# A change to a kernel

A Trainium2 kernel in raw Bass. Each change is traced through the code before it is run; then its result is given, and at the end why.

## The inputs

From the reference program:

~~~python
kernel_name = 'mk_hybrid_d1_jaxref_r8_5f1b7d'
~~~

The reference program's inputs, by name, type and shape:

~~~text
L0_attn_a_x: float32 [8, 512, 128]
L0_attn_a_w_qkv: float32 [128, 384]
L0_attn_a_b_qkv: float32 [384]
L0_attn_a_w_out: float32 [128, 128]
L0_attn_a_b_out: float32 [128]
L0_attn_a_ln_g: float32 [128]
L0_attn_a_ln_b: float32 [128]
L0_attn_b_Wq: float32 [128, 128]
L0_attn_b_Wk: float32 [128, 128]
L0_attn_b_Wv: float32 [128, 128]
L0_attn_b_Wo: float32 [128, 128]
L0_ffn_Wr: float32 [8, 128]
L0_ffn_br: float32 [8]
L0_ffn_W1: float32 [8, 512, 128]
L0_ffn_b1: float32 [8, 512]
L0_ffn_W2: float32 [8, 128, 512]
L0_ffn_b2: float32 [8, 128]
L0_ffn_ln_w: float32 [128]
L0_ffn_ln_b: float32 [128]
~~~

## The kernel

This version passes the check below. Parts that the changes do not touch are left out, as marked.

~~~python
from contextlib import ExitStack
import concourse.bass as bass
import concourse.mybir as mybir
from concourse.alu_op_type import AluOpType as ALU
F32 = mybir.dt.float32
F32R = mybir.dt.float32r
BF16 = mybir.dt.bfloat16
U32 = mybir.dt.uint32
ACT = mybir.ActivationFunctionType
AX = mybir.AxisListType
P = 128
B, L, D = 8, 512, 128
T = L // P
NH, HD = 16, 8
HS = 32
NG = NH // 4
E, F = 8, 512
FT = F // P
J = E * FT
# ... lines 20 to 31 left out
def build(nc, x, out, w):
    ctx = ExitStack()
    with ctx:
        def sb(name, shape, dt=F32):
            return ctx.enter_context(nc.sbuf_tensor(name, shape, dt))
        S = {}
        def sem(name, per):
            S[name] = ctx.enter_context(nc.semaphore(name))
            PER[name] = per
        def wait(eng, name, n, k):
            v = at(name, n, k)
            if not isinstance(v, int) or v > 0:
                eng.wait_ge(S[name], v)
# ... lines 45 to 47 left out
        head_mask = sb("head_mask", [P, P])
# ... lines 49 to 56 left out
        pick = sb("pick", [2 * E, E, P], F32R)
# ... lines 58 to 60 left out
        b2 = sb("b2", [2 * E, D])
        wsh, wsl = sb("wsh", [P, 2, NG * P], F32R), sb("wsl", [P, 2, NG * P], F32R)
        wvh, wvl = sb("wvh", [P, D], F32R), sb("wvl", [P, D], F32R)
        wo = sb("wo", [P, D])
        wqkv = sb("wqkv", [P, 3 * D])
        wout = sb("wout", [P, D])
        wrh, wrl = sb("wrh", [P, E], F32R), sb("wrl", [P, E], F32R)
        bkv = sb("bkv", [P, 2 * D])
        bout = sb("bout", [P, D])
        lnw, lnb = sb("lnw", [P, D]), sb("lnb", [P, D])
        br = sb("br", [P, E])
        cols = sb("cols", [P, 3])
        x0, xa, nrm = sb("x0", [P, T, D]), sb("xa", [P, T, D]), sb("nrm", [P, T, D])
        x1, x2, x3 = sb("x1", [P, T, D]), sb("x2", [P, T, D]), sb("x3", [P, T, D])
        h = [sb("h1", [P, T, D]), sb("h3", [P, T, D])]
        z = sb("z", [P, T, D])
        hh = [sb("hh0", [P, L], F32R), sb("hh1", [P, L], F32R)]
        hl = [sb("hl0", [P, L], F32R), sb("hl1", [P, L], F32R)]
        xnT = sb("xnT", [P, L])
        qT = sb("qT", [P, L])
        kv = sb("kv", [P, T, 2 * D])
        sm = sb("sm", [P, P])
        smx = sb("smx", [P, 4])
        cwT = [sb("cwT0", [2 * E, L], F32R), sb("cwT1", [2 * E, L], F32R)]
        mix = sb("mix", [P, E, L])
# ... lines 86 to 92 left out
        stack = [[parts[:, (2 * g + s) * L:(2 * g + s + 1) * L] for s in range(2)] for g in range(NG)]
        stack_low = [parts[:, (8 + s) * L:(9 + s) * L] for s in range(2)]
        V = sb("V", [P, T, NH, HS])
        hmax = sb("hmax", [P, NG, 4, T])
# ... lines 97 to 100 left out
        o = sb("o", [P, T, D])
        LNS = ["la", "lb", "l1", "l2", "l3", "z1", "z2"]
# ... lines 103 to 113 left out
        bank = [ctx.enter_context(nc.psum_tensor(f"bank{k}", [P, L], F32)) for k in range(8)]
        PV, MISC = bank[6], bank[7]
# ... lines 116 to 119 left out
        sem("x_loaded", 16)
# ... lines 121 to 135 left out
        sem("weighted_done", E)
# ... lines 137 to 141 left out
            sem(f"x{2 * int(s) - 1}_biased", 1)
        for t in "123":
            sem(f"t{t}_turned", 1)
            sem(f"t{t}_high", 1)
            sem(f"t{t}_low", 1)
        for r in "12":
            sem(f"r{r}_logits", 1)
            sem(f"r{r}_pick", 10)
            sem(f"r{r}_ratio", 1)
            sem(f"r{r}_share", 9)
# ... lines 152 to 158 stand in the diff
        sem("kv_done", 2)
        sem("kv_biased", 2)
        sem("q_done", 1)
        sem("q_biased", 1)
        sem("ktv_done", 1)
        sem("ktv_max", 2)
        sem("ktv_exp", 1)
        sem("ktv_soft", 2)
        sem("lin_mixed", 1)
        sem("lin_copied", 1)
        sem("lin_out", 1)
        sem("x1_done", 1)
        sem("stack_mm", 2 * NG)
        sem("stack_low", 2 * NG)
        sem("stack_done", 2 * NG)
# ... lines 174 to 177 left out
        sem("max_spread", 2 * NG)
        sem("max_turned", NG)
        sem("max_in_q", NG)
        sem("pair_mm", 3 * NH)
        sem("exp_done", 3 * NH)
        sem("pv_done", NG)
        sem("pv_copied", NG)
        sem("pv_turned", NG)
        sem("inv_done", NG)
        sem("o_normed", NG)
# ... lines 188 to 190 left out
        sem("x3_done", 1)
# ... lines 192 to 201 left out
        def _(sp):
            def load(name, dst, src):
                sp.dma_start(dst, src).then_inc(S["ld_" + name], 16)
            sp.dma_start(x0[:, :, :], x_tiles[0]).then_inc(S["x_loaded"], 16)
# ... lines 206 to 208 left out
            load("bq", cols[:, 2:3], w["bqkv"][0:D].rearrange("(p a) -> p a", a=1))
            load("bkv", bkv[:, :], w["bqkv"][D:3 * D].partition_broadcast(P))
            load("bout", bout[:, :], w["bout"].partition_broadcast(P))
            load("wout", wout[:, :], w["wout"])
            load("w1", mix[:, :, :], w["w1"].rearrange("p (e n) -> p e n", e=E))
# ... lines 214 to 225 left out
            def body(i, second, more):
                if more:
                    wait(sp, "x1_done", i, 1)
                    sp.dma_start(x0[:, :, :], x_tiles[i + 1]).then_inc(S["x_loaded"], 16)
                if second:
# ... lines 231 to 235 left out
        def _(gp):
            consts = [0]
            def const(ins):
                ins.then_inc(S["pool_const"], 1)
# ... lines 240 to 246 left out
            const(nc.gpsimd.memset(head_mask[:, :], 0.0))
            hm = head_mask[:, :].rearrange("p (h e) -> p h e", e=HD)
# ... lines 249 to 268 left out
            for half in range(2):
                pk = (xnT, qT)[half]
# ... lines 271 to 277 left out
            def rstd(k, n, eps):
# ... lines 279 to 281 left out
                nc.gpsimd.tensor_scalar(ve[:, :], mv[:, :, 1], eps, None, ALU.add).then_inc(S[k + "_vareps"], 1)
# ... lines 283 to 287 left out
            def moe_sum(n, e):
                wait(gp, "weighted_done", n, e + 1)
                if e > 1:
                    wait(gp, "summed", n, e - 1)
                nc.gpsimd.tensor_tensor(acc[:, :], acc[:, :], weighted[e % 2], ALU.add).then_inc(S["summed"], 1)
            def bias_x(s, xt, n):
                k = ("l1", "l3")[s]
                wait(gp, k + "_normed", n, T)
                nc.gpsimd.tensor_tensor(xt[:, :, :], xt[:, :, :], lnb[:, None, :].to_broadcast([P, T, D]),
                                        ALU.add).then_inc(S[f"x{2 * s + 1}_biased"], 1)
            def linear_1(n):
                rstd("la", n, 1e-5)
                wait(gp, "la_normed", n, T)
                nc.gpsimd.tensor_tensor(x0[:, :, :], x0[:, :, :], xa[:, :, :], ALU.add).then_inc(S["x0_sums"], 1)
            def linear_1b(n):
                rstd("lb", n, 1e-5)
                wait(gp, "x0_sums", n, 1)
                nc.gpsimd.tensor_tensor(x0[:, :, :], x0[:, :, :], bout[:, None, :].to_broadcast([P, T, D]),
                                        ALU.add).then_inc(S["x0_sums"], 1)
# ... lines 307 to 309 left out
                router(1, n)
            gp.wait_ge(S["ld_bout"], 16)
            wait(gp, "z_stored", 0, 16)
            linear_1(0)
            linear_1b(0)
            linear_2(0)
            def body(i, second, more):
                if not (isinstance(i, int) and i == B):
                    n1 = 2 * i - 1 if second else 0
                    for e in range(1, E):
# ... lines 320 to 325 stand in the diff
                    rstd("l3", i - 1, 1e-5)
                    bias_x(1, x3, i - 1)
                    router(2, i - 1)
                if second:
                    n2 = 2 * i if not (isinstance(i, int) and i == B) else 2 * i - 1
                    last = isinstance(i, int) and i == B
                    for e in range(1, E):
                        if e == 1 and not last:
                            rstd("z1", i, 1e-12)
                            rstd("l2", i, 1e-5)
                        if e == 2 and more:
                            linear_1(i + 1)
                        if e == 3 and more:
                            linear_1b(i + 1)
                        moe_sum(n2, e)
                    if last:
                        rstd("z2", i - 1, 1e-12)
                        return
                else:
                    rstd("z1", i, 1e-12)
                    rstd("l2", i, 1e-5)
                    linear_1(i + 1)
                    linear_1b(i + 1)
                if second:
                    rstd("z2", i - 1, 1e-12)
                if more:
                    linear_2(i + 1)
            every_iteration(gp, body)
        @block.scalar
        def _(ac):
            def act(out_, in_, fn, name, **kw):
                return nc.scalar.activation(out_, in_, fn, **kw).then_inc(S[name], 1)
            def high_part(t, slot, n):
                wait(ac, f"t{t}_turned", n, 1)
                act(hh[slot][:, :], MISC[:, :], ACT.Copy, f"t{t}_high")
# ... lines 361 to 369 stand in the diff
                nc.scalar.activation(g32[j % RG], bank[j % 4][:, :], ACT.Gelu, bias=b1[:, j:j + 1])
                wait(ac, "down_done", n, j - RG + 1)
                act(gh[j % RG], bank[j % 4][:, :], ACT.Gelu, "gelu_done", bias=b1[:, j:j + 1])
            def moe(n, beside):
# ... lines 374 to 382 stand in the diff
                wait(ac, "ktv_max", n, 2)
                act(sm[:, :], sm[:, :], ACT.Exp, "ktv_exp", bias=smx[:, 0:1], accum_out=smx[:, 1:2])
                wait(ac, "lin_mixed", n, 1)
                act(xnT[:, :], MISC[:, :], ACT.Copy, "lin_copied")
# ... lines 387 to 398 stand in the diff
            def body(i, second, more):
                last = isinstance(i, int) and i == B
# ... lines 401 to 425 stand in the diff
                    if last:
# ... lines 427 to 433 stand in the diff
                    wait(ac, "stack_done", i, u - 1)
                    act(stack_low[u % 2], bank[u % 6][:, :], ACT.Copy, "stack_low", scale=low_rows[:, s:s + 1])
                wait(ac, "v_mm", i, 1)
                act(V[:, :, :, 0:HD], MISC[:, :].rearrange("p (t h d) -> p t h d", t=T, d=HD), ACT.Copy, "v_done")
                if more:
                    linear_2(i + 1)
                for s in range(NH + LAG):
                    if s >= LAG:
                        hd = s - LAG
                        if hd >= RP:
                            wait(ac, "pv_done", i, (hd - RP) // 4 + 1)
                        pr = work[:, (hd % RP) * PW:(hd % RP + 1) * PW]
                        for u, (lo, hi) in enumerate(((0, 512), (512, 1024), (1024, 1280))):
                            wait(ac, "pair_mm", i, 3 * hd + u + 1)
                            act(pr[:, lo:hi], bank[3 + u][:, 0:hi - lo], ACT.Exp, "exp_done", scale=SCALE)
                    if more:
                        if s == 4:
# ... lines 451 to 457 stand in the diff
                        wait(ac, "pv_done", i, g + 1)
                        wait(ac, "pv_turned", i, g)
                        act(oT[:, :], PV[:, :], ACT.Copy, "pv_copied")
                wait(ac, "pv_done", i, NG)
                wait(ac, "pv_turned", i, NG - 1)
                act(oT[:, :], PV[:, :], ACT.Copy, "pv_copied")
                wait(ac, "o_turned", i, 1)
                act(oT[:, :], MISC[:, :], ACT.Copy, "o_copied")
            every_iteration(ac, body)
        @block.vector
        def _(ve):
            def stats(k, src, n, ready=None):
                st, mv, _, _ = ln[k]
                for t in range(T):
                    if ready is not None:
                        ready(t)
                    nc.vector.bn_stats(st[:, t, :], src[:, t, :]).then_inc(S[k + "_stats"], 1)
                wait(ve, k + "_stats", n, T)
                settle(ve)
                for t in range(T):
                    nc.vector.bn_aggr(mv[:, t, :], st[:, t, :]).then_inc(S[k + "_moments"], 1)
            def norm(k, dst, src, n):
                st, mv, _, rs = ln[k]
                wait(ve, k + "_rstd", n, 1)
                for t in range(T):
                    nc.vector.tensor_scalar(dst[:, t, :], src[:, t, :], mv[:, t, 0:1], rs[:, t:t + 1],
                                            ALU.subtract, ALU.mult).then_inc(S[k + "_normed"], 1)
# ... lines 485 to 490 left out
            def low_part(t, slot, n):
                wait(ve, f"t{t}_high", n, 1)
                nc.vector.tensor_tensor(hl[slot][:, :], MISC[:, :], hh[slot][:, :].bitcast(F32),
                                        ALU.subtract).then_inc(S[f"t{t}_low"], 1)
            def router_1(r, n):
                k = f"r{r}_pick"
                wait(ve, f"r{r}_logits", n, 1)
                nc.vector.tensor_tensor(lg[:, :, :], MISC[:, 0:T * E].rearrange("p (t e) -> p t e", e=E),
                                        br[:, None, :].to_broadcast([P, T, E]), ALU.add).then_inc(S[k], 1)
# ... lines 500 to 507 left out
            def router_2(r, n):
# ... lines 509 to 512 left out
                nc.vector.tensor_scalar(one_more[:, :], ratio[:, :], 1.0, None, ALU.add).then_inc(S[k], 1)
# ... lines 514 to 522 left out
                                        share[:, :, :, None].to_broadcast([P, T, 2, E]),
                                        ALU.mult).then_inc(S[k], 1)
                wait(ve, k, n, 6)
                nc.vector.tensor_tensor(cw[:, :, :], chosen[:, :, 0, :], chosen[:, :, 1, :], ALU.add).then_inc(S[k], 1)
                wait(ve, k, n, 7)
                nc.vector.tensor_copy(cwp[:, :, 0:E].bitcast(F32R), cw[:, :, :]).then_inc(S[k], 1)
                wait(ve, k, n, 8)
                nc.vector.tensor_tensor(cwp[:, :, E:2 * E], cw[:, :, :], cwp[:, :, 0:E], ALU.subtract).then_inc(S[k], 1)
            def moe_split(n, j):
                wait(ve, "gelu_done", n, j + 1)
# ... lines 533 to 553 stand in the diff
                nc.vector.tensor_tensor(z[:, :, :], MISC[:, :].rearrange("p (t d) -> p t d", t=T), h[s - 1][:, :, :],
                                        ALU.add).then_inc(S[f"z{s}_resid"], 1)
                wait(ve, f"z{s}_resid", n, 1)
                stats(f"z{s}", z, n)
            def end_moe_2(s, n, xin, dst):
                norm(f"z{s}", z, z, n)
                wait(ve, f"z{s}_normed", n, T)
                nc.vector.tensor_tensor(z[:, :, :], z[:, :, :], lnw[:, None, :].to_broadcast([P, T, D]),
                                        ALU.mult).then_inc(S[f"z{s}_affine"], 1)
                wait(ve, f"z{s}_affine", n, 1)
                wait(ve, f"x{2 * s - 1}_biased", n, 1)
                nc.vector.tensor_tensor(dst[:, :, :], z[:, :, :], xin[:, :, :], ALU.add).then_inc(S[f"z{s}_affine"], 1)
            def linear_1a(n):
                wait(ve, "x_loaded", n, 16)
                stats("la", x0, n)
                norm("la", xa, x0, n)
            def linear_1b(n):
                stats("lb", xa, n, lambda t: wait(ve, "la_normed", n, t + 1))
                norm("lb", nrm, xa, n)
# ... lines 573 to 583 stand in the diff
                wait(ve, "ktv_exp", n, 1)
                nc.vector.reciprocal(smx[:, 2:3], smx[:, 1:2]).then_inc(S["ktv_soft"], 1)
                wait(ve, "ktv_soft", n, 1)
                nc.vector.tensor_scalar(sm[:, :], sm[:, :], smx[:, 2:3], None, ALU.mult).then_inc(S["ktv_soft"], 1)
            def linear_2b(n):
                wait(ve, "lin_out", n, 1)
                wait(ve, "x0_sums", n, 2)
                nc.vector.tensor_tensor(x1[:, :, :], MISC[:, :].rearrange("p (t d) -> p t d", t=T), x0[:, :, :],
                                        ALU.add).then_inc(S["x1_done"], 1)
                wait(ve, "x1_done", n, 1)
                stats("l1", x1, n)
            split.n = 0
            ve.wait_ge(S["pool_const"], POOL_CONSTS)
            nc.vector.tensor_copy(pick[:, 0:E // 2, :], xnT[0:2 * E, :].rearrange("p (e n) -> p e n", n=P)).then_inc(S["dve_const"], 1)
            nc.vector.tensor_copy(pick[:, E // 2:E, :], qT[0:2 * E, :].rearrange("p (e n) -> p e n", n=P)).then_inc(S["dve_const"], 1)
            split.n = 2
            for k in ("bkv", "wr", "br"):
                ve.wait_ge(S["ld_" + k], 16)
            split(wrh[:, :], wrl[:, :], lg[:, 0, :], None)
            ve.wait_ge(S["dve_const"], split.n)
# ... lines 604 to 609 stand in the diff
            low_part(1, 0, 0)
            router_1(1, 0)
            router_2(1, 0)
            ve.wait_ge(S["ld_w1"], 16)
# ... lines 614 to 619 stand in the diff
            ve.wait_ge(S["w1_split"], 1)
            nc.vector.memset(smx[:, 3:4], 0.0).then_inc(S["w2_split"], 1)
            for k in ("wk", "wq", "wv", "lnw"):
                ve.wait_ge(S["ld_" + k], 16)
            for s in range(2):
                dst = x3[:, :, :].rearrange("p t (g r) -> p (t g) r", r=HS)
                src = x2[:, s, :].rearrange("p (h d) -> p h d", d=HD)
                nc.vector.memset(x3[:, :, :], 0.0).then_inc(S["dve_const"], 1)
                split.n += 1
                ve.wait_ge(S["dve_const"], split.n)
# ... lines 630 to 634 left out
                ve.wait_ge(S["dve_const"], split.n)
            split(wvh[:, :], wvl[:, :], x2[:, 2, :], None)
            ve.wait_ge(S["dve_const"], split.n)
            assert split.n == DVE_CONSTS
            def body(i, second, more):
                last = isinstance(i, int) and i == B
                def beside_1(j):
                    if not second:
                        return
                    if j == 0:
# ... lines 645 to 684 stand in the diff
                    norm("l3", h[1], x3, i - 1)
# ... lines 686 to 694 stand in the diff
                    wait(ve, "z1_affine", i, 2)
                    stats("l2", x2, i)
                    norm("l2", nrm, x2, i)
                    low_part(2, 0, i)
                    linear_1a(i + 1)
                    stats("lb", xa, i + 1, lambda t: wait(ve, "la_normed", i + 1, t + 1))
# ... lines 701 to 706 stand in the diff
                    return
                for u in range(2 * NG):
                    g, s = u // 2, u % 2
                    wait(ve, "stack_low", i, u + 1)
                    nc.vector.scalar_tensor_tensor(
                        out=stack[g][s], in0=bank[u % 6][:, :], scalar=max_rows[:, s:s + 1],
                        in1=stack_low[u % 2].bitcast(F32), op0=ALU.add, op1=ALU.subtract,
                    ).then_inc(S["stack_done"], 1)
                if second:
                    end_moe_1(2, i - 1, ("z1_affine", i, 2))
                if more:
                    linear_2a(i + 1)
                for s in range(NH + LAG):
                    if s < NH:
                        g, j = s // 4, s % 4
                        for k, qt in enumerate((3, 2, 0, 1)):
# ... lines 723 to 727 left out
                            nc.vector.tensor_tensor_reduce(
                                junk[:, k % 2, 0:n_], bank[b_][:, c:c + n_], causal[:, L - n_:L], 1.0, NEG,
                                ALU.add, ALU.max, hmax[:, g, j, qt:qt + 1]).then_inc(S["max_done"], 1)
# ... lines 731 to 739 left out
                    if s >= 5 and (s - 5) % 4 == 0 and (s - 5) // 4 < NG:
                        g = (s - 5) // 4
                        wait(ve, "max_turned", i, g + 1)
                        nc.vector.tensor_tensor(stack[g][1], stack[g][1].bitcast(F32), MISC[:, :],
                                                ALU.subtract).then_inc(S["max_in_q"], 1)
                    if second:
                        if s == 2:
                            end_moe_2(2, i - 1, x3, z)
                    if more:
                        if s == 2:
                            linear_2b(i + 1)
                        if s == 3:
                            norm("l1", h[0], x1, i + 1)
                        if s == 4:
                            low_part(1, 0, i + 1)
                        if s == 5:
# ... lines 756 to 761 stand in the diff
                wait(ve, "wo_done", i, 1)
                nc.vector.tensor_tensor(x3[:, :, :], MISC[:, :].rearrange("p (t d) -> p t d", t=T), x2[:, :, :],
                                        ALU.add).then_inc(S["x3_done"], 1)
            def normalize(i, g):
                wait(ve, "pv_turned", i, g + 1)
                if g > 0:
                    wait(ve, "o_normed", i, g)
                elif True:
                    wait(ve, "o_normed", i, 0)
                src = MISC[:, :].rearrange("p (t j r) -> p t j r", t=T, r=HS)
                nc.vector.reciprocal(inv[:, :, :], src[:, :, :, HD]).then_inc(S["inv_done"], 1)
                wait(ve, "inv_done", i, g + 1)
                nc.vector.tensor_tensor(
                    o[:, :, :].rearrange("p t (g j d) -> p t g j d", g=NG, d=HD)[:, :, g], src[:, :, :, 0:HD],
                    inv[:, :, :, None].to_broadcast([P, T, 4, HD]), ALU.mult).then_inc(S["o_normed"], 1)
# ... lines 777 to 787 stand in the diff
                    ready(t)
                    ins = nc.tensor.transpose(MISC[:, t * P:(t + 1) * P], src[:, t, :], ident[:, :])
                ins.then_inc(S[name], 1)
            def three(dst, ah, al, bh, bl, start=True, stop=True):
                nc.tensor.matmul(dst, ah, bh, start=start, stop=False)
                nc.tensor.matmul(dst, al, bh, start=False, stop=False)
                return nc.tensor.matmul(dst, ah, bl, start=False, stop=stop)
            def moe_up(n, j, slot):
                c = slice(j * P, (j + 1) * P)
                wait(pe, "gelu_done", n, j - 3)
                three(bank[j % 4][:, :], w1h[:, c], w1l[:, c], hh[slot][:, :], hl[slot][:, :]).then_inc(S["up_done"], 1)
            def moe_down(n, j):
                e, f = j // FT, j % FT
                c = slice(j * P, (j + 1) * P)
                wait(pe, "split_done", n, j + 1)
                if f == 0:
                    wait(pe, "weighted_done", n, e - 1)
                three(bank[4 + e % 2][:, :], w2h[:, c], w2l[:, c], gh[j % RG], gl[j % RG],
                      start=f == 0, stop=f == FT - 1).then_inc(S["down_done"], 1)
            def moe(n, slot, beside):
                for j in range(3):
                    moe_up(n, j, slot)
                for j in range(J):
                    moe_down(n, j)
                    if j + 3 < J:
                        moe_up(n, j + 3, slot)
                    beside(j)
            def moe_back(s, n, nmoe):
                misc_free((f"z{s}_resid", n, 1))
                wait(pe, "summed", nmoe, E - 1)
                for t in range(T):
                    c = slice(t * P, (t + 1) * P)
                    nc.tensor.matmul(MISC[:, c], acc[:, c], ident[:, :], start=True, stop=False)
                    ins = nc.tensor.matmul(MISC[:, c], cwT[s - 1][:, c].bitcast(F32), b2[:, :], start=False, stop=True)
                ins.then_inc(S[f"z{s}_back"], 1)
            def router_1(r, slot, t_, n):
                misc_free((f"r{r}_pick", n, 1))
                for t in range(T):
                    c = slice(t * P, (t + 1) * P)
                    ins = three(MISC[:, t * E:(t + 1) * E], hh[slot][:, c], hl[slot][:, c], wrh[:, :], wrl[:, :])
                ins.then_inc(S[f"r{r}_logits"], 1)
            def router_2(r, n):
                misc_free((f"r{r}_cwT", n, 1))
                wait(pe, f"r{r}_share", n, 9)
                for t in range(T):
# ... lines 833 to 859 stand in the diff
                wait(pe, "ktv_soft", n, 2)
                nc.tensor.matmul(MISC[:, :], sm[:, :], qT[:, :], start=True, stop=True).then_inc(S["lin_mixed"], 1)
            def linear_2b(n):
                misc_free(("x1_done", n, 1))
                for t in range(T):
                    c = slice(t * P, (t + 1) * P)
                    ins = nc.tensor.matmul(MISC[:, c], xnT[:, c], wout[:, :], start=True, stop=True)
                ins.then_inc(S["lin_out"], 1)
            pe.wait_ge(S["pool_const"], POOL_CONSTS)
            pe.wait_ge(S["ld_wqkv"], 16)
# ... lines 870 to 875 stand in the diff
            pe.wait_ge(S["dve_const"], 4)
            router_1(1, 0, 1, 0)
            router_2(1, 0)
            for e in range(E):
                spread_mix(1, 0, e)
            for k in ("b2a", "b2b", "wo"):
                pe.wait_ge(S["ld_" + k], 16)
            pe.wait_ge(S["dve_const"], DVE_CONSTS)
# ... lines 884 to 918 stand in the diff
                        wait(pe, "exp_done", i - 1, 3 * NH)
                    moe(2 * i - 1 if second else 0, 0, beside_1)
                else:
                    n = i - 1
                    turn(h[1], lambda t: wait(pe, "l3_normed", n, t + 1), "t3_turned", n, ("t3_low", n, 1))
                    router_1(2, 1, 3, n)
                    router_2(2, n)
                    for e in range(E):
                        spread_mix(2, n, e)
                if second:
                    if last:
                        wait(pe, "max_done", i - 1, 4 * NH)
                        wait(pe, "exp_done", i - 1, 3 * NH)
                    moe(2 * i - 1 if last else 2 * i, 1, beside_2)
                else:
                    moe_back(1, i, 0)
# ... lines 935 to 940 stand in the diff
                nmoe = 2 * i if second else 0
                wait(pe, "gelu_done", nmoe, J)
                wait(pe, "weighted_done", nmoe, E)
                for u in range(2 * NG):
                    g, s = u // 2, u % 2
                    c = slice(g * P, (g + 1) * P)
                    wait(pe, "stack_done", i, u - 5)
                    if u == 0:
                        wait(pe, "t2_low", i, 1)
                    three(bank[u % 6][:, :], wsh[:, s, c], wsl[:, s, c], hh[0][:, :], hl[0][:, :]
                          ).then_inc(S["stack_mm"], 1)
                misc_free(("v_done", i, 1))
                for t in range(T):
                    c = slice(t * P, (t + 1) * P)
                    ins = three(MISC[:, c], hh[0][:, c], hl[0][:, c], wvh[:, :], wvl[:, :])
                ins.then_inc(S["v_mm"], 1)
                if second:
                    moe_back(2, i - 1, 2 * i)
                if more:
                    linear_2a(i + 1)
                for s in range(NH + LAG):
                    if s < NH:
                        g, rows = s // 4, slice((s % 4) * HS, (s % 4 + 1) * HS)
                        if s == 0:
                            wait(pe, "stack_done", i, 2 * NG)
                        for b_, tiles in enumerate(((3,), (2, 0), (1,))):
                            wait(pe, "max_done", i, 4 * (s - 1) + (1, 3, 4)[b_])
                            for qt in tiles:
                                c0 = Q_BANK[qt][1]
                                ins = nc.tensor.matmul(
                                    bank[b_][:, c0:c0 + (qt + 1) * P], stack[g][1][rows, qt * P:(qt + 1) * P],
                                    stack[g][0][rows, 0:(qt + 1) * P], start=True, stop=True)
                            ins.then_inc(S["logit_mm"], 1)
                    if s >= 5 and (s - 5) % 4 == 0 and (s - 5) // 4 < NG:
# ... lines 975 to 977 left out
                    if s >= LAG:
# ... lines 979 to 981 left out
                        for u, tiles in enumerate(((0,), (1, 3), (2,))):
                            wait(pe, "exp_done", i, 3 * (hd - 1) + u + 1)
                            for kt in tiles:
# ... lines 985 to 988 left out
                                ins = nc.tensor.matmul(bank[b_][:, c0:c0 + P], ident_b[:, :], later[:, :],
                                                       start=False, stop=True)
                            ins.then_inc(S["pair_mm"], 1)
                    if more:
                        n = i + 1
                        if s == 1:
                            linear_2b(n)
                        if s == 4:
                            turn(h[0], lambda t: wait(pe, "l1_normed", n, t + 1), "t1_turned", n, ("t1_low", n, 1))
                        if s == 5:
# ... lines 999 to 1006 stand in the diff
                        values_back(i, (s - LAG - 6) // 4)
                values(i, NG - 1)
                values_back(i, NG - 1)
                turn(o, lambda t: wait(pe, "o_normed", i, NG) if t == 0 else None, "o_turned", i, ("o_copied", i, 1))
                misc_free(("x3_done", i, 1))
                for t in range(T):
                    c = slice(t * P, (t + 1) * P)
                    ins = nc.tensor.matmul(MISC[:, c], oT[:, c], wo[:, :], start=True, stop=True)
# ... lines 1015 to 1021 stand in the diff
                        hd = 4 * g + j
                        a = (hd % RP) * PW + K_OFF[kt]
                        ins = nc.tensor.matmul(PV[j * HS:(j + 1) * HS, kt * P:L], V[:, kt, hd, :],
                                               work[:, a:a + L - kt * P], start=kt == 0, stop=kt == T - 1,
                                               skip_group_check=True)
                ins.then_inc(S["pv_done"], 1)
            def values_back(i, g):
                misc_free(("o_normed", i, g + 1))
                wait(pe, "pv_copied", i, g + 1)
                for t in range(T):
                    ins = nc.tensor.transpose(MISC[:, t * P:(t + 1) * P], oT[:, t * P:(t + 1) * P], ident[:, :])
                ins.then_inc(S["pv_turned"], 1)
# ... lines 1034 to 1036 left out
def kernel(**a):
# ... lines 1038 to 1045 left out
    laid = {
# ... lines 1047 to 1059 left out
        "w1": c(w1.reshape(E * F, D).T),
        "b1": c(f("L0_ffn_b1").reshape(J, P).T),
        "w2": c(w2.reshape(E, D, FT, P).transpose(3, 0, 2, 1).reshape(P, J * D)),
# ... lines 1063 to 1069 left out
    out = nc.dram_tensor("out", (B, L, D), F32, kind="ExternalOutput").ap()
# ... lines 1071 to 1073 left out
~~~

## The check

Each version is built for the chip and then run in the instruction-level simulator with its race detector on. The run must end, and the outputs must be finite and agree with the reference within bounds. A version can fail by a data race, a semaphore race, a deadlock, NaN or inf, wrong values, a read of memory that it has not written, or a refusal by the build. The simulator fills memory that was never written with NaN and refuses most reads of bytes that still belong to an earlier tile.

## Change 1, to the kernel above

~~~diff
--- before.py
+++ after.py
@@ -152,7 +152,8 @@
             sem(f"r{r}_turned", 1)
             sem(f"r{r}_cwT", 1)
             sem(f"r{r}_spread", E)
-            sem(f"r{r}_mix", E)
+            sem(f"r{r}_mix_even", E // 2)
+            sem(f"r{r}_mix_odd", E // 2)
         sem("x0_sums", 2)
         sem("xn_turned", 1)
         sem("xn_ready", 1)
@@ -320,6 +321,7 @@
                         if second and e == 1:
                             rstd("l3", i - 1, 1e-5)
                             bias_x(1, x3, i - 1)
+                        if second and e == 2:
                             router(2, i - 1)
                         moe_sum(n1, e)
                 else:
@@ -361,9 +363,11 @@
             def router(r, n):
                 wait(ac, f"r{r}_turned", n, 1)
                 act(cwT[r - 1][:, :], MISC[0:2 * E, :], ACT.Copy, f"r{r}_cwT")
-            def mix_copy(r, n, e):
+            def mix_copy(r, n, e, nmoe=None):
                 wait(ac, f"r{r}_spread", n, e + 1)
-                act(mix[:, e, :], MISC[:, :], ACT.Copy, f"r{r}_mix")
+                if nmoe is not None:
+                    wait(ac, "weighted_done", nmoe, e + 1)
+                act(mix[:, e, :], MISC[:, :], ACT.Copy, f"r{r}_mix_even")
             def moe_gelu(n, j):
                 wait(ac, "up_done", n, j + 1)
                 wait(ac, "split_done", n, j - RG + 1)
@@ -374,9 +378,10 @@
                 for j in range(J):
                     moe_gelu(n, j)
                     beside(j)
-            def linear_1(n):
+            def linear_1a(n):
                 wait(ac, "xn_turned", n, 1)
                 act(xnT[:, :], MISC[:, :], ACT.Identity, "xn_ready", scale=cols[:, 0:1], bias=cols[:, 1:2])
+            def linear_1b(n):
                 wait(ac, "q_done", n, 1)
                 act(qT[:, :], MISC[:, :], ACT.Identity, "q_biased", bias=cols[:, 2:3])
             def linear_2(n):
@@ -387,12 +392,13 @@
             for k in ("g", "b", "bq"):
                 ac.wait_ge(S["ld_" + k], 16)
             ac.wait_ge(S["dve_const"], 2)
-            linear_1(0)
+            linear_1a(0)
+            linear_1b(0)
             linear_2(0)
             high_part(1, 0, 0)
             router(1, 0)
             ac.wait_ge(S["w1_split"], 1)
-            for e in range(E):
+            for e in range(0, E, 2):
                 mix_copy(1, 0, e)
             ac.wait_ge(S["ld_b1"], 16)
             ac.wait_ge(S["w2_split"], 1)
@@ -401,25 +407,28 @@
                 def beside_1(j):
                     if not second:
                         return
-                    if j == 5:
+                    if j == 6:
                         high_part(3, 1, i - 1)
-                    if j == 9:
+                    if j == 17:
                         router(2, i - 1)
-                    if j >= 12 and (j - 12) % 3 == 0 and (j - 12) // 3 < 6:
-                        mix_copy(2, i - 1, (j - 12) // 3)
+                    if j in (21, 25, 29):
+                        mix_copy(2, i - 1, (j - 21) // 2, 2 * i - 1)
                 def beside_2(j):
-                    if j in (0, 1) and not last:
-                        mix_copy(2, i - 1, 6 + j)
-                    if j == 10 and not last:
+                    if j == 0 and not last:
+                        mix_copy(2, i - 1, 6, 2 * i - 1)
+                    if j == 14 and not last:
                         high_part(2, 0, i)
-                    if j == 20 and more:
-                        linear_1(i + 1)
+                    if more:
+                        if j == 21:
+                            linear_1a(i + 1)
+                        if j == 29:
+                            linear_1b(i + 1)
                 if not last:
                     moe(2 * i - 1 if second else 0, beside_1)
                 else:
                     high_part(3, 1, i - 1)
                     router(2, i - 1)
-                    for e in range(E):
+                    for e in range(0, E, 2):
                         mix_copy(2, i - 1, e)
                 if second:
                     moe(2 * i - 1 if last else 2 * i, beside_2)
@@ -427,7 +436,8 @@
                         return
                 else:
                     high_part(2, 0, i)
-                    linear_1(i + 1)
+                    linear_1a(i + 1)
+                    linear_1b(i + 1)
                 for u in range(2 * NG):
                     g, s = u // 2, u % 2
                     wait(ac, "stack_mm", i, u + 1)
@@ -451,7 +461,7 @@
                             high_part(1, 0, i + 1)
                         if s == 7:
                             router(1, i + 1)
-                        if s >= 8 and s < 16:
+                        if s in (8, 10, 12, 14):
                             mix_copy(1, i + 1, s - 8)
                     if s >= LAG + 5 and (s - LAG - 5) % 4 == 0:
                         g = (s - LAG - 5) // 4
@@ -533,21 +543,25 @@
                 wait(ve, "down_done", n, j - RG + 1)
                 nc.vector.tensor_tensor(gl[j % RG], g32[j % RG], gh[j % RG].bitcast(F32),
                                         ALU.subtract).then_inc(S["split_done"], 1)
-            def moe_weigh(n, e):
+            def mix_copy(r, n, e, nmoe=None):
+                wait(ve, f"r{r}_spread", n, e + 1)
+                if nmoe is not None:
+                    wait(ve, "weighted_done", nmoe, e + 1)
+                nc.vector.tensor_copy(mix[:, e, :], PV[:, :]).then_inc(S[f"r{r}_mix_odd"], 1)
+            def moe_weigh(n, e, r, nb):
                 wait(ve, "down_done", n, FT * e + FT)
+                wait(ve, f"r{r}_mix_even" if e % 2 == 0 else f"r{r}_mix_odd", nb, e // 2 + 1)
                 if e >= 2:
                     wait(ve, "summed", n, e - 2)
                 nc.vector.tensor_tensor(acc[:, :] if e == 0 else weighted[e % 2], bank[4 + e % 2][:, :],
                                         mix[:, e, :], ALU.mult).then_inc(S["weighted_done"], 1)
-            def moe(n, first_e, beside):
+            def moe(n, r, nb, beside):
                 for j in range(J):
                     moe_split(n, j)
                     if j >= 5 and (j - 5) % FT == 0:
-                        if j == 5:
-                            first_e()
-                        moe_weigh(n, (j - 5) // FT)
+                        moe_weigh(n, (j - 5) // FT, r, nb)
                     beside(j)
-                moe_weigh(n, E - 1)
+                moe_weigh(n, E - 1, r, nb)
             def end_moe_1(s, n, z_free):
                 wait(ve, f"z{s}_back", n, 1)
                 wait(ve, *z_free)
@@ -573,11 +587,13 @@
             def linear_1c(n):
                 for c in range(2):
                     wait(ve, "kv_done", n, c + 1)
-                    nc.vector.tensor_tensor(kv[:, 2 * c:2 * c + 2, :], MISC[:, :].rearrange("p (t d) -> p t d", t=2),
+                    nc.vector.tensor_tensor(kv[:, 2 * c:2 * c + 2, :],
+                                            (MISC, PV)[c][:, :].rearrange("p (t d) -> p t d", t=2),
                                             bkv[:, None, :].to_broadcast([P, 2, 2 * D]),
                                             ALU.add).then_inc(S["kv_biased"], 1)
+            def linear_1d(n):
                 wait(ve, "ktv_done", n, 1)
-                nc.vector.tensor_tensor(sm[:, :], MISC[:, 0:P], head_mask[:, :], ALU.add).then_inc(S["ktv_max"], 1)
+                nc.vector.tensor_tensor(sm[:, :], PV[:, 0:P], head_mask[:, :], ALU.add).then_inc(S["ktv_max"], 1)
                 wait(ve, "ktv_max", n, 1)
                 nc.vector.tensor_reduce(smx[:, 0:1], sm[:, :], AX.X, ALU.max, negate=True).then_inc(S["ktv_max"], 1)
             def linear_2a(n):
@@ -604,6 +620,7 @@
             linear_1a(0)
             linear_1b(0)
             linear_1c(0)
+            linear_1d(0)
             linear_2a(0)
             linear_2b(0)
             norm("l1", h[0], x1, 0)
@@ -614,6 +631,8 @@
             split(w1h[:, :], w1l[:, :], mix[:, :, :].rearrange("p e n -> p (e n)"), None)
             ve.wait_ge(S["dve_const"], split.n)
             nc.vector.memset(smx[:, 3:4], 0.0).then_inc(S["w1_split"], 1)
+            for e in range(1, E, 2):
+                mix_copy(1, 0, e)
             ve.wait_ge(S["ld_w2"], 16)
             split(w2h[:, :], w2l[:, :], work[:, 0:J * P], None)
             ve.wait_ge(S["dve_const"], split.n)
@@ -645,40 +664,49 @@
                         stats("l3", x3, i - 1)
                     if j == 2:
                         norm("l3", h[1], x3, i - 1)
-                    if j == 5:
+                    if j == 7:
                         low_part(3, 1, i - 1)
-                    if j == 6:
+                    if j == 11:
                         router_1(2, i - 1)
-                    if j == 8:
+                    if j == 13:
                         router_2(2, i - 1)
+                    if j in (21, 25, 29):
+                        mix_copy(2, i - 1, (j - 21) // 2 + 1, 2 * i - 1)
                 def beside_2(j):
                     if last:
                         return
-                    if j == 1:
+                    if j == 0:
+                        mix_copy(2, i - 1, 7, 2 * i - 1)
+                    if j == 4:
                         end_moe_1(1, i, ("z_stored", i, 0))
-                    if j == 3:
+                    if j == 6:
                         end_moe_2(1, i, x1, x2)
                         wait(ve, "z1_affine", i, 2)
                         stats("l2", x2, i)
-                    if j == 6:
+                    if j == 8:
                         wait(ve, "xn_turned", i, 1)
                         norm("l2", nrm, x2, i)
-                    if j == 10:
+                    if j == 15:
                         low_part(2, 0, i)
                     if more:
+                        if j == 10:
+                            wait(ve, "x_loaded", i + 1, 16)
+                            stats("la", x0, i + 1)
                         if j == 12:
-                            linear_1a(i + 1)
+                            norm("la", xa, x0, i + 1)
                         if j == 14:
                             stats("lb", xa, i + 1, lambda t: wait(ve, "la_normed", i + 1, t + 1))
                         if j == 16:
                             wait(ve, "t2_turned", i, 1)
                             norm("lb", nrm, xa, i + 1)
-                        if j == 20:
+                        if j == 25:
                             linear_1c(i + 1)
+                        if j == 30:
+                            linear_1d(i + 1)
                 if not last:
                     if second:
                         wait(ve, "x3_done", i - 1, 1)
-                    moe(2 * i - 1 if second else 0, lambda: wait(ve, "z2_back", i - 2, 1) if False else None, beside_1)
+                    moe(2 * i - 1 if second else 0, 1, i, beside_1)
                 else:
                     wait(ve, "x3_done", i - 1, 1)
                     stats("l3", x3, i - 1)
@@ -686,9 +714,10 @@
                     low_part(3, 1, i - 1)
                     router_1(2, i - 1)
                     router_2(2, i - 1)
+                    for e in range(1, E, 2):
+                        mix_copy(2, i - 1, e)
                 if second:
-                    moe(2 * i - 1 if last else 2 * i,
-                        (lambda: None) if last else (lambda: wait(ve, "z1_back", i, 1)), beside_2)
+                    moe(2 * i - 1 if last else 2 * i, 2, i - 1, beside_2)
                 else:
                     end_moe_1(1, i, ("z_stored", i, 0))
                     end_moe_2(1, i, x1, x2)
@@ -701,6 +730,7 @@
                     wait(ve, "t2_turned", i, 1)
                     norm("lb", nrm, xa, i + 1)
                     linear_1c(i + 1)
+                    linear_1d(i + 1)
                 if last:
                     end_moe_1(2, i - 1, ("z_stored", i - 1, 16))
                     end_moe_2(2, i - 1, x3, z)
@@ -756,6 +786,8 @@
                             router_1(1, i + 1)
                         if s == 6:
                             router_2(1, i + 1)
+                        if s in (8, 10, 12, 14):
+                            mix_copy(1, i + 1, s - 7)
                     if s >= LAG + 6 and (s - LAG - 6) % 4 == 0:
                         normalize(i, (s - LAG - 6) // 4)
                 normalize(i, NG - 1)
@@ -777,11 +809,11 @@
             every_iteration(ve, body)
         @block.tensor
         def _(pe):
-            read_by = [None]
-            def misc_free(reader):
-                if read_by[0] is not None:
-                    wait(pe, *read_by[0])
-                read_by[0] = reader
+            read_by = {}
+            def misc_free(reader, which="MISC"):
+                if which in read_by:
+                    wait(pe, *read_by[which])
+                read_by[which] = reader
             def turn(src, ready, name, n, reader):
                 misc_free(reader)
                 for t in range(T):
@@ -833,27 +865,31 @@
                     ins = nc.tensor.transpose(MISC[0:2 * E, t * P:(t + 1) * P], cwp[:, t, :], ident[:, :])
                 ins.then_inc(S[f"r{r}_turned"], 1)
             def spread_mix(r, n, e):
-                misc_free((f"r{r}_mix", n, e + 1))
+                if e % 2 == 0:
+                    misc_free((f"r{r}_mix_even", n, e // 2 + 1))
+                else:
+                    misc_free((f"r{r}_mix_odd", n, e // 2 + 1), "PV")
                 wait(pe, f"r{r}_cwT", n, 1)
-                nc.tensor.matmul(MISC[:, :], pick[:, e, :], cwT[r - 1][:, :], start=True, stop=True
+                nc.tensor.matmul((MISC, PV)[e % 2][:, :], pick[:, e, :], cwT[r - 1][:, :], start=True, stop=True
                                  ).then_inc(S[f"r{r}_spread"], 1)
             def linear_1a(n):
                 turn(nrm, lambda t: wait(pe, "lb_normed", n, t + 1), "xn_turned", n, ("xn_ready", n, 1))
             def linear_1b(n):
                 for c in range(2):
-                    misc_free(("kv_biased", n, c + 1))
+                    misc_free(("kv_biased", n, c + 1), ("MISC", "PV")[c])
                     if c == 0:
                         wait(pe, "xn_ready", n, 1)
                     for t in range(2 * c, 2 * c + 2):
-                        ins = nc.tensor.matmul(MISC[:, (t % 2) * 2 * D:(t % 2 + 1) * 2 * D], xnT[:, t * P:(t + 1) * P],
+                        ins = nc.tensor.matmul((MISC, PV)[c][:, (t % 2) * 2 * D:(t % 2 + 1) * 2 * D], xnT[:, t * P:(t + 1) * P],
                                                wqkv[:, D:3 * D], start=True, stop=True)
                     ins.then_inc(S["kv_done"], 1)
+            def linear_1c(n):
                 misc_free(("q_biased", n, 1))
                 nc.tensor.matmul(MISC[:, :], wqkv[:, 0:D], xnT[:, :], start=True, stop=True).then_inc(S["q_done"], 1)
-                misc_free(("ktv_max", n, 1))
+                misc_free(("ktv_max", n, 1), "PV")
                 wait(pe, "kv_biased", n, 2)
                 for t in range(T):
-                    ins = nc.tensor.matmul(MISC[:, 0:P], kv[:, t, 0:D], kv[:, t, D:2 * D], start=t == 0, stop=t == T - 1)
+                    ins = nc.tensor.matmul(PV[:, 0:P], kv[:, t, 0:D], kv[:, t, D:2 * D], start=t == 0, stop=t == T - 1)
                 ins.then_inc(S["ktv_done"], 1)
             def linear_2a(n):
                 misc_free(("lin_copied", n, 1))
@@ -870,6 +906,7 @@
             pe.wait_ge(S["ld_wout"], 16)
             linear_1a(0)
             linear_1b(0)
+            linear_1c(0)
             linear_2a(0)
             linear_2b(0)
             turn(h[0], lambda t: wait(pe, "l1_normed", 0, t + 1), "t1_turned", 0, ("t1_low", 0, 1))
@@ -884,35 +921,35 @@
             def body(i, second, more):
                 last = isinstance(i, int) and i == B
                 if second:
-                    read_by[0] = ("x3_done", i - 1, 1)
+                    read_by["MISC"] = ("x3_done", i - 1, 1)
+                    read_by["PV"] = ("pv_copied", i - 1, NG)
                 def beside_1(j):
                     if not second:
                         return
                     n = i - 1
-                    if j == 4:
+                    if j == 3:
                         turn(h[1], lambda t: wait(pe, "l3_normed", n, t + 1), "t3_turned", n, ("t3_low", n, 1))
-                    if j == 6:
+                    if j == 8:
                         router_1(2, 1, 3, n)
-                    if j == 9:
+                    if j == 14:
                         router_2(2, n)
-                    if j >= 12 and (j - 12) % 3 == 0 and (j - 12) // 3 < 6:
-                        e = (j - 12) // 3
-                        wait(pe, "weighted_done", 2 * i - 1, e + 1)
-                        spread_mix(2, n, e)
+                    if j in (18, 22, 26, 30):
+                        spread_mix(2, n, (j - 18) // 2)
+                        spread_mix(2, n, (j - 18) // 2 + 1)
                 def beside_2(j):
                     if last:
                         return
-                    if j in (0, 1):
-                        spread_mix(2, i - 1, 6 + j)
                     if j == 1:
                         moe_back(1, i, 2 * i - 1)
-                    if j == 9:
+                    if j == 10:
                         turn(nrm, lambda t: wait(pe, "l2_normed", i, t + 1), "t2_turned", i, ("t2_low", i, 1))
                     if more:
-                        if j == 19:
+                        if j == 18:
                             linear_1a(i + 1)
-                        if j == 20:
+                        if j == 22:
                             linear_1b(i + 1)
+                        if j == 26:
+                            linear_1c(i + 1)
                 if not last:
                     if second:
                         wait(pe, "max_done", i - 1, 4 * NH)
@@ -935,6 +972,7 @@
                     turn(nrm, lambda t: wait(pe, "l2_normed", i, t + 1), "t2_turned", i, ("t2_low", i, 1))
                     linear_1a(i + 1)
                     linear_1b(i + 1)
+                    linear_1c(i + 1)
                 if last:
                     moe_back(2, i - 1, 2 * i - 1)
                     return
@@ -999,8 +1037,9 @@
                             router_1(1, 0, 1, n)
                         if s == 7:
                             router_2(1, n)
-                        if 8 <= s < 16:
+                        if 8 <= s < 16 and s % 2 == 0:
                             spread_mix(1, n, s - 8)
+                            spread_mix(1, n, s - 7)
                     if s >= LAG + 4 and (s - LAG - 4) % 4 == 0:
                         values(i, (s - LAG - 4) // 4)
                     if s >= LAG + 6 and (s - LAG - 6) % 4 == 0:
@@ -1015,7 +1054,7 @@
                 ins.then_inc(S["wo_done"], 1)
             def values(i, g):
                 wait(pe, "v_done", i, 1)
-                wait(pe, "pv_copied", i, g)
+                misc_free(("pv_copied", i, g + 1), "PV")
                 wait(pe, "exp_done", i, 3 * (4 * g + 4))
                 for kt in range(T):
                     for j in range(4):
~~~

### Trace

1. The diff, in order.
- Semaphores: `r{r}_mix` (8 per n) becomes `r{r}_mix_even` and `r{r}_mix_odd` (4 each).
- Pool: `router(2, i-1)` moves from e == 1 to e == 2.
- ACT: `mix_copy` does even e only, with an optional wait on `weighted_done`; `linear_1` splits; the beside slots move.
- DVE: a new `mix_copy` copies odd e from PV (bank 6); `moe_weigh` waits on the mix semaphores; `first_e` is dropped; `linear_1c` reads MISC and PV; `linear_1d` reads PV; slots move.
- PE: `read_by` is kept per bank; odd spreads, kv half 1 and ktv go to PV; `values` uses `misc_free`; slots move.

2. Operands. The new `nc.vector.tensor_copy(mix[:, e, :], PV[:, :])` reads fp32 PSUM and writes SBUF on VectorE, which the Trainium skill's PSUM page allows. `linear_1c` has one PSUM input, and `bkv` is in SBUF. Spreads are 512 fp32 columns, which is one bank. Two more semaphores are needed; no SBUF is added.

3. Do the counts fit? ACT increments even at e = 0,2,4,6 and DVE increments odd at 1,3,5,7, which is 4 each per n. The PE reader `e // 2 + 1` gives 1..4. In `moe_weigh`, e=7 waits for odd 4 and e=6 for even 4. First-half moe uses `1, i`, second `2, i - 1`, last `2, i - 1`; these match the n used by the copies (r1 for i is copied at 0 or in iteration i-1, r2 for n = i-1). They agree.

4. Beside 1, as a pipeline. PE runs down(j), up(j+3), beside(j); down(j) needs split(j), and split(j) needs gelu(j). So PE at j may wait on DVE or ACT besides below j, and ACT or DVE at j may wait on PE besides up to j-3.
- l3: DVE norm at 2, PE turn at 3, ACT high at 6, DVE low at 7, PE router_1 at 8 (waits `t3_low`), DVE router_1 at 11, DVE router_2 at 13, PE router_2 at 14, ACT router at 17, PE spread at 18, both copies at 21, next spread at 22. Each gap fits.
- Last group: PE at 30 spreads 6 and 7; ACT and DVE copy them in beside 2 at j=0, and PE first needs MISC again at j=1. PE down(1) already needs split(1), which follows both copies.

5. Does the Pool move block DVE router_2? Pool reaches e == 2 after `moe_sum(n1, 1)`, which needs `weighted_done` 2, so weigh(1) at DVE j=9. Router_1 follows at 11 and router_2 at 13. Next, `moe_sum` 2 is first needed by weigh(4) at j=21. No cycle; the interior of Pool's router is left out.

6. Is `mix[:, e]` overwritten before its old reader? r2 copies at j=21, 25, 29 and beside 2's 0 wait for `weighted_done` of 2i-1, e+1. Weigh(0) and weigh(1) ran at 5 and 9, weigh(4) at 21, weigh(5) at 25, weigh(6) at 29 and weigh(7) after the loop, all before the matching copies in DVE order. For r1 copies at s = 8..14 there is no nmoe; PE earlier ran `wait(pe, "weighted_done", nmoe, E)` before the stack, and the copies wait on a later PE `r1_spread`. In the last iteration the previous one supplied that same PE wait. Ordered.

7. The removed `first_e` held acc until `z1_back`. Does weigh(0) of the second moe overwrite acc while PE reads it? Weigh(0) is at j=5; DVE beside 2 at j=4 calls `end_moe_1`, whose first line is `wait(ve, f"z{s}_back", n, 1)`. PE's `moe_back` is in beside 2 at j=1. That closes it. In the last iteration no `moe_back(1)` exists, and the earlier moe_back(2) was awaited by its `end_moe_1`.

8. Beside 2. z1: PE back 1, DVE 4, DVE 6 (`z1_rstd` from Pool e == 1, ahead of any blocking sum), norm l2 at 8, PE turn at 10, ACT high 14, DVE low 15, PE `linear_1a` 18 (needs `t2_low` and `lb_normed`).
- la: stats 10; norm 12 needs Pool's e == 2, after weigh(1) at 9.
- lb: stats 14, norm 16; Pool's e == 3 comes after `moe_sum` 2, which needs weigh(2) at 13. Fine.
- ACT `linear_1a` 21, PE kv 22, DVE `linear_1c` 25, PE q and ktv 26, ACT q 29, DVE `linear_1d` 30. Each keeps the lag.

9. The banks. kv half 0 in MISC and half 1 in PV: q in MISC waits `kv_biased` 1 through `misc_free`; ktv in PV waits `kv_biased` 2. Half 1 into PV waits odd 4 of r2, done at beside 2's 0. The lin_mixed matmul reads qT, so does it wait for `q_biased`? The v matmul's `misc_free` waits on it before; in the preamble `linear_2a`'s own does. `sm` and `xnT` are rewritten only after PE's later increments. Closed.

10. PV shared by odd spreads and `values`. Spreads come at s = 8,10,12,14, `values` at LAG+4+4g; LAG is left out, so both parities are tried.
- LAG=3: values(0) at s=7, ACT copies PV at s=8 but after its `mix_copy(e=0)`. PE at s=8 issues spread 0 to MISC first, so ACT's copy needs only spread 1; then ACT copies PV and spread 1 into PV proceeds. Values(1) at 11, PE at 12 alike: spread 4 first, and the copy's `pv_turned` 1 came at s=9.
- LAG=4: values(0) at s=8 follows spread 1 and waits odd 1, which DVE gives at s=8 after logits PE issued at the top of s=8. No cycle.
- values(NG-1) follows the loop, so `read_by["PV"] = ("pv_copied", i - 1, NG)` names the true last reader. `values_back` uses MISC with `o_normed`, and a spread after it waits for that.

11. Accumulation bits: spread and kv use start=True, stop=True; `values` starts each 32-row quadrant with kt=0 over all of 0:L. By the Trainium skill's PSUM page that clears and sets the bits for those quadrants, so old PV contents do not leak in.

12. Preamble. DVE's odd copies follow the `w1_split` increment, after waiting for the split that read mix; ACT waits `w1_split`. Spread 1 into PV waits `ktv_max`. ACT and DVE alternate with no cross wait, so spreads 0..7 drain. The non-second and last branches call `linear_1c`, `linear_1d` and odd copies in matching order.

13. Weighing. No fault was met. Riskiest is weigh(0) into acc after `first_e` is gone, closed by `end_moe_1` at j=4; next is PV sharing, closed by `misc_free(("pv_copied", i, g + 1), "PV")`. A leftover `r1_mix` use in lines not printed is the remaining doubt. A pass is forecast.

Verdict before the run: it passes the check (chance of passing: 85 in 100).

### Result

The version passed the check.

## Why change 1 passed

A near version deadlocked:

~~~text
DeadlockException: Deadlock detected!
simulate(): machine quiescent with 14 timeline(s) still parked — deadlock:
  Core 0: PE waits for ACT, ACT waits for PE.
  The program has branches, so an instruction said to be still to come may never run.
  Core 0: PE is stuck at I-6265 (EventSemaphore, just before kernel.py:821): r1_mix_even (Sem190) is 4 and must be >= 5. ACT I-1077 (Activation, kernel.py:359) would add 1, but comes 3 instructions after I-1071, where ACT is stuck; 7 more instructions would add 
~~~

From that version to this one:

~~~diff
--- before.py
+++ after.py
@@ -462,6 +462,6 @@
                         if s == 7:
                             router(1, i + 1)
-                        if s in (9, 11, 13, 15):
-                            mix_copy(1, i + 1, s - 9)
+                        if s in (8, 10, 12, 14):
+                            mix_copy(1, i + 1, s - 8)
                     if s >= LAG + 5 and (s - LAG - 5) % 4 == 0:
                         g = (s - LAG - 5) // 4
@@ -787,6 +787,6 @@
                         if s == 6:
                             router_2(1, i + 1)
-                        if s in (9, 11, 13, 15):
-                            mix_copy(1, i + 1, s - 8)
+                        if s in (8, 10, 12, 14):
+                            mix_copy(1, i + 1, s - 7)
                     if s >= LAG + 6 and (s - LAG - 6) % 4 == 0:
                         normalize(i, (s - LAG - 6) // 4)
~~~

The rule comes from the code. Each queue runs its blocks in order, and PE may not refill MISC until the last reader has signalled. The tightest place is the head loop.

At s = 8 PE issues `spread_mix(1, n, s - 8)` into MISC, with reader `r1_mix_even`. At s = 9 the condition `(s - 5) % 4 == 0` holds, so PE refills MISC for `max_turned` (those PE lines are left out; DVE's `max_in_q` reads MISC). This block precedes PE's `if s >= LAG:` block, which issues `pair_mm`. ACT runs its Exps first in each trip, and they wait on `pair_mm`.

With `if s in (8, 10, 12, 14):` ACT copies after the Exps of s = 8, whose pairs PE issued before the spread, so the copy is done without any work of s = 9.

The near version copied at s = 9, after the Exps of s = 9. PE needed that copy before its s = 9 pairs, and ACT needed those pairs before the copy. The message agrees: `r1_mix_even` is 4 and must be >= 5, since the preamble made 4 and the first even copy for n = 1 is the fifth. I-1077 comes 3 instructions after I-1071, which fits the three Exps. That ACT waits on `pair_mm` is likely; the message names only PE.

On a chip. No chip run of this version is shown, and a pass in the simulator leaves that open.

The trace in hindsight. The forecast was right. Step 10 came nearest: it followed the spreads at s = 8, 10, 12, 14 against `values` in PV, and its orders hold for both values of LAG tried. It never tested the MISC refill at s = 9 against ACT's even copy, the place where the near version hung, and step 13 ranked acc as the riskiest access instead. One clause of step 10 is a slip: ACT's `mix_copy` of e = 0 needs spread 0 (`r1_spread` count 1), not spread 1, and the order it draws holds only so. Step 10 rested on an unprinted LAG, and step 5 on a left-out router. The pass settles step 13's doubt about a leftover `r1_mix` use, and that this schedule drains in the simulator.

To carry over. When a bank's reader is assigned to a loop slot, list every later refill of that bank on PE and check that the reader's queue reaches its copy without needing anything PE issues after that refill.
